# A change to a kernel

A Trainium2 kernel in raw Bass. Each change is traced through the code before it is run; then its result is given, and at the end why.

## The inputs

From the reference program:

~~~python
kernel_name = 'mk_hybrid_d2_jaxref_r8_e9aa1a'
~~~

The reference program's inputs, by name, type and shape:

~~~text
L0_attn_a_x: float32 [8, 512, 128]
L0_attn_a_Wq: float32 [128, 128]
L0_attn_a_bq: float32 [128]
L0_attn_a_Wk: float32 [128, 128]
L0_attn_a_bk: float32 [128]
L0_attn_a_Wv: float32 [128, 128]
L0_attn_a_bv: float32 [128]
L0_attn_a_Wo: float32 [128, 128]
L0_attn_a_bo: float32 [128]
L0_attn_b_W_qkv: float32 [128, 384]
L0_attn_b_u_qkv: float32 [384]
L0_attn_b_sigma_qkv: float32 [1]
L0_attn_b_W_proj: float32 [128, 128]
L0_attn_b_u_proj: float32 [128]
L0_attn_b_sigma_proj: float32 [1]
L0_ffn_Wr: float32 [128, 8]
L0_ffn_W1: float32 [8, 128, 512]
L0_ffn_W2: float32 [8, 512, 128]
L1_attn_a_norm1_w: float32 [128]
L1_attn_a_norm2_w: float32 [128]
L1_attn_a_g_wq: float32 [128, 128]
L1_attn_a_g_kv_down: float32 [128, 32]
L1_attn_a_g_k_up: float32 [32, 32]
L1_attn_a_g_v_up: float32 [32, 32]
L1_attn_a_g_wo: float32 [128, 128]
L1_attn_a_l_wq: float32 [128, 128]
L1_attn_a_l_wk: float32 [128, 32]
L1_attn_a_l_wv: float32 [128, 32]
L1_attn_a_l_wo: float32 [128, 128]
L1_attn_b_Wu: float32 [256, 128]
L1_attn_b_bu: float32 [256]
L1_attn_b_Wv: float32 [256, 128]
L1_attn_b_bv: float32 [256]
L1_attn_b_Wo: float32 [128, 256]
L1_attn_b_bo: float32 [128]
L1_attn_b_zero: float32 [8, 1]
L1_attn_b_pos: float32 [8, 255]
L1_ffn_qweights: int32 [6, 128, 128]
L1_ffn_scales: float32 [6, 128, 8]
L1_ffn_biases: float32 [6, 128]
L1_ffn_lora_a: float32 [6, 32, 128]
L1_ffn_lora_b: float32 [6, 128, 32]
L1_ffn_ln_gamma: float32 [3, 128]
L1_ffn_ln_beta: float32 [3, 128]
~~~

## The kernel

This version passes the check below. Parts that the changes do not touch are left out, as marked.

~~~python
from contextlib import ExitStack
import numpy as np
import concourse.bass as bass
from concourse import mybir
F32 = mybir.dt.float32
BF16 = mybir.dt.bfloat16
FP16 = mybir.dt.float16
I32 = mybir.dt.int32
U32 = mybir.dt.uint32
ALU = mybir.AluOpType
ACT = mybir.ActivationFunctionType
AX = mybir.AxisListType
P = 128
B, S = 8, 512
T = S // P
# ... lines 16 to 26 left out
        self.sem, self.per, self.lead = sem, per, lead
    def at(self, n, c=None):
        c = self.per if c is None else c
        return n * self.per + (self.lead * self.per + c)
# ... lines 31 to 39 left out
    def at(self, n, p, c=None):
        c = self.per if c is None else c
        return n * (self.per // 2) + (self.lead * self.per + c - p * (self.per // 2))
# ... lines 43 to 50 left out
    def sb(self, name, shape, dt):
        return self.ctx.enter_context(self.nc.sbuf_tensor(f"{self.name}_{name}", shape, dt))
    def counter(self, name, per=1, lead=0):
        self.sems.append(self.ctx.enter_context(self.nc.semaphore(f"{self.name}_{name}")))
        s = Signal(self.sems[-1], per, lead)
        if lead:
            self.credits.append(s)
        return s
# ... lines 59 to 61 left out
        for sem in s.sems if lead else []:
# ... lines 63 to 88 left out
def tiles(n):
    return bass.ds(n * T, T)
def keep_awake(pe, k, o, times, start=True):
    for _ in range(times):
        pe.matmul(o, k.nothing, k.onesb.unsqueeze(1).to_broadcast([P, T, P]), start=start, stop=True, skip_group_check=True)
# ... lines 94 to 103 left out
class Norm:
    PER = {"layer": 2, "rms": 4, "layer_rms": 4}
    def __init__(self, st, res, eps, kind, second=None, second_steps=0, keep=None, out=None):
# ... lines 107 to 122 left out
    def stats(self, dve, n, p):
        steps = Steps(dve, self.stats_done, n)
        for j in range(T):
            ins = dve.bn_stats(self.sums[:, p, j, :], self.res[:, bass.ds(n * T + j, 1), :].rearrange("p a b -> p (a b)"))
        steps.did(ins)
        steps.settle()
        for j in range(T):
            ins = dve.bn_aggr(self.mv[:, p, j, :], self.sums[:, p, j, :])
        steps.did(ins)
        steps.end()
# ... lines 133 to 139 left out
        steps = Steps(pool, self.pool_steps, n)
# ... lines 141 to 158 left out
    def first_out(self, n, p, j):
        if self.keep is None:
            return self.out[:, p, j, :]
        return self.keep[:, bass.ds(n * T + j, 1), :].rearrange("p a b -> p (a b)")
    def apply(self, dve, n, p, free, free_at):
# ... lines 164 to 168 left out
        for j in range(T):
            x = self.res[:, bass.ds(n * T + j, 1), :].rearrange("p a b -> p (a b)")
# ... lines 171 to 183 left out
class Feed:
    def __init__(self, st, k, norm, turned_bank):
        self.norm, self.k, self.bank = norm, k, turned_bank
# ... lines 187 to 189 left out
    def vector(self, dve, n, p):
        self.norm.apply(dve, n, p, self.turned, self.turned.at(n - 2))
        self.norm.stats(dve, n + 1, 1 - p)
# ... lines 193 to 199 left out
    def scalar(self, act, n, p, users, users_at):
        if self.norm.out2 is not None:
            self.norm.apply_second(act, n, p, self.turned, self.turned.at(n - 2))
        act.wait_ge(self.turned.sem, self.turned.at(n))
# ... lines 204 to 210 stand in the diff
    def routed(m):
        return 0 <= m < B - 1
    with Stage(nc, "lin") as st:
        bank = [k.ps[:, i, :] for i in range(8)]
        ps_x, ps_q, ps_kv, ps_sum, ps_out = bank[0], bank[1], k.ps[:, 2:4, :], bank[4], bank[7]
# ... lines 216 to 258 left out
        def _(sp):
            derived.load_first(sp)
# ... lines 261 to 266 stand in the diff
                pool.wait_ge(stats_done.sem, stats_done.at(n))
                need(pool, powered, powered.at(n - 1))
# ... lines 269 to 275 left out
            derived.clear_rows(pool)
            pool.memset(minus_half[:, :], -0.5).then_inc(ones_set.sem, 1)
            pool.wait_ge(ones_set.sem, 1)
            derived.rest_rows(pool)
# ... lines 280 to 284 left out
            derived.wait_first(pool)
# ... lines 286 to 288 left out
            for n in range(2, STEP_COUNT):
                scatters = 2 * T if 0 <= n - 4 < route.full else 0
                if scatters:
                    route.number(pool, n - 4)
                for i in range(scatters // 2):
                    route.scatter(pool, n - 4, i)
                if routed(n - 2):
# ... lines 296 to 301 stand in the diff
                act.wait_ge(powered.sem, powered.at(n))
                need(act, x_turned, x_turned.at(n - 2))
                for j in range(T):
                    ins = act.activation(entry[:, n % 2, j, :], k.x[:, n * T + j, :], ACT.Identity, bias=shift[:, n, j:j + 1],
                                         scale=rstd[:, n, j:j + 1])
                ins.then_inc(normed.sem, 1)
# ... lines 308 to 311 left out
            def exponent_q(n):
                act.wait_ge(q_ready.sem, q_ready.at(n))
                need(act, phi, phi.at(n - 1, 2))
                act.activation(eq[:, :], ps_q, ACT.Exp, bias=k.bq).then_inc(eq_ready.sem, 1)
# ... lines 316 to 322 left out
            def copy_quotients(n):
                act.wait_ge(q_turned.sem, q_turned.at(n))
                need(act, out_ready, out_ready.at(n - 2))
                act.activation(aT[:, n % 2, :], ps_sum, ACT.Copy).then_inc(aT_ready.sem, 1)
            derived.split_rows(act)
            apply(0)
            derived.wait_first(act)
            for n in range(STEP_COUNT):
                if n < B:
                    copy_xT(n)
                if routed(n - 3):
                    route.apply(act, n - 3)
                if n < B:
                    exponent_q(n)
                if routed(n - 4):
                    route.exponent(act, n - 4)
# ... lines 339 to 341 left out
                if n + 1 < B:
                    apply(n + 1)
# ... lines 344 to 350 left out
        def _(pe):
# ... lines 352 to 357 left out
            def project(n):
# ... lines 359 to 362 left out
                pe.matmul(ps_q, k.WqT, xT[:, n % 2, :], start=True, stop=True).then_inc(q_ready.sem, 1)
# ... lines 364 to 369 left out
            def sums(n):
# ... lines 371 to 373 left out
                for j in range(T):
                    ins = pe.matmul(ps_sum[:, 0:QUOT], phik[:, n % 2, j, :], vone[:, n % 2, j, :], start=(j == 0), stop=(j == T - 1))
# ... lines 376 to 382 left out
            def output(n):
                pe.wait_ge(divided.sem, divided.at(n))
                for j in range(T):
                    ins = pe.transpose(ps_sum[:, j * P:(j + 1) * P], quot[:, j, :], k.ident)
# ... lines 387 to 393 left out
            derived.wait_first(pe)
            derived.wait_rows(pe)
            pe.wait_ge(ones_set.sem, 3)
            for n in range(STEP_COUNT):
# ... lines 398 to 403 left out
                if routed(n - 4):
                    route.rank(pe, n - 4, ps_x)
# ... lines 406 to 413 left out
                if routed(n - 3):
                    last = min(n, B - 1)
# ... lines 416 to 421 stand in the diff
                derived.wait_x(dve, n)
                need(dve, stats_done, stats_done.at(n - 1))
                for j in range(T):
                    ins = dve.bn_stats(bn[:, j, :], k.x[:, n * T + j, :])
                ins.then_inc(stats_done.sem, 1)
                dve.wait_ge(stats_done.sem, stats_done.at(n, 1))
                for j in range(T):
                    ins = dve.bn_aggr(mv[:, n, j, :], bn[:, j, :])
                ins.then_inc(stats_done.sem, 1)
            def phi_q(n):
                dve.wait_ge(eq_ready.sem, eq_ready.at(n))
                need(dve, phi, phi.at(n - 1))
                dve.tensor_scalar(rq[:, :], ps_q, k.bq, 0.0, ALU.add, ALU.max).then_inc(phi.sem, 1)
# ... lines 435 to 445 left out
            def mask(n):
                dve.wait_ge(sums_ready.sem, sums_ready.at(n))
                need(dve, numden_ready, numden_ready.at(n - 2))
                dve.tensor_tensor(kvbd[:, n % 2, :], ps_sum[:, 0:QUOT], k.headmask2, ALU.mult).then_inc(masked.sem, 1)
# ... lines 450 to 466 left out
            for n in range(4):
                stats(n)
            derived.wait_first(dve)
            for n in range(STEP_COUNT):
                if 0 <= n - 2 < B:
                    add(n - 2)
                if routed(n - 4):
                    route.read_logits(dve, n - 4, ps_q)
                if n in (1, 2):
                    stats(2 * n + 2)
                    stats(2 * n + 3)
# ... lines 478 to 485 left out
                if routed(n - 4):
                    route.gates(dve, n - 4)
                    route.aim(dve, n - 4, ps_x)
# ... lines 489 to 491 left out
                    phi_k(n)
# ... lines 493 to 500 stand in the diff
REGION = REGION_TILES * P
RING = 12
EXACT = 2 * NT
STEPS = EXACT + E - 1
IDLE = STEPS - EXACT
SORTED_ROWS = E * REGION + IDLE * P
# ... lines 507 to 510 left out
class Routing:
    def __init__(self, st, k, depth, idle, full):
        self.st, self.k, self.depth, self.idle, self.full = st, k, depth, idle, full
        self.sure = full * 2 * T - (E - 1)
        self.row = st.sb("row", [P, depth, T, 2, ROW], F32)
# ... lines 516 to 536 left out
        self.fill = st.sb("fill", [P, E + idle, ROW], F32)
# ... lines 538 to 547 left out
        self.steps = st.counter("route_steps", 13)
        self.ranks_ready = st.counter("ranks_ready")
        self.dest_set = st.counter("dest_set")
        self.scattered = [Signal(k.rows_scattered[p], 2 * T * 16, k.batches_scattered[p]) for p in range(depth)]
        for m in range(B):
# ... lines 553 to 558 stand in the diff
    def early_tiles(self, st):
        self.edge_i = st.sb("edge_i", [1, 2, E], I32)
# ... lines 561 to 572 left out
        self.expert_of = st.sb("expert_of", [1, STEPS], I32)
        self.tile_of = st.sb("tile_of", [1, STEPS], I32)
    def rest_tiles(self, st):
        after = STEPS - self.sure
# ... lines 577 to 599 left out
    def stats(self, dve, m):
        if m > 0:
            dve.wait_ge(self.powered.sem, self.powered.at(m - 1))
        for j in range(T):
            ins = dve.bn_stats(self.bn[:, j, :], self.k.x[:, m * T + j, :])
        ins.then_inc(self.stats_done.sem, 1)
        dve.wait_ge(self.stats_done.sem, self.stats_done.at(m, 1))
        for j in range(T):
            ins = dve.bn_aggr(self.mv[:, j, :], self.bn[:, j, :])
        ins.then_inc(self.stats_done.sem, 1)
        dve.wait_ge(self.stats_done.sem, self.stats_done.at(m, 2))
        dve.tensor_scalar(self.tmp[:, :], self.mv[:, :, 1], 1e-5, None, ALU.add)
        dve.tensor_scalar(self.minus_mean[:, :], self.mv[:, :, 0], -1.0, None, ALU.mult).then_inc(self.stats_done.sem, 1)
# ... lines 613 to 619 left out
    def apply(self, act, m):
        act.wait_ge(self.powered.sem, self.powered.at(m))
        self.gone(act, m - self.depth)
        for j in range(T):
            ins = act.activation(self.row[:, m % self.depth, j, 0, 0:P], self.k.x[:, m * T + j, :], ACT.Identity, bias=self.shift[:, j:j + 1],
                                 scale=self.rstd[:, j:j + 1])
        ins.then_inc(self.normed.sem, 1)
# ... lines 627 to 644 left out
    def read_logits(self, dve, m, bank):
        dve.wait_ge(self.logits_ready.sem, self.logits_ready.at(m))
        if m > 0:
            dve.wait_ge(self.steps.sem, self.steps.at(m - 1))
        dve.tensor_copy(self.logit[:, :, :], bank[:, 0:T * E].rearrange("p (j e) -> p j e", j=T)).then_inc(self.steps.sem, 1)
    def choose(self, dve, m):
        self.choose_best(dve, m)
        self.choose_index(dve, m)
        self.choose_hot(dve, m)
    def choose_best(self, dve, m):
        dve.wait_ge(self.steps.sem, self.steps.at(m, self.LOGIT))
        for j in range(T):
            ins = dve.max(self.best[:, j, :], self.logit[:, j, :])
        ins.then_inc(self.steps.sem, 1)
    def choose_index(self, dve, m):
        dve.wait_ge(self.steps.sem, self.steps.at(m, self.BEST))
        for j in range(T):
            ins = dve.max_index(self.index[:, j, :], self.best[:, j, :], self.logit[:, j, :])
        ins.then_inc(self.steps.sem, 1)
        if m > 0:
            dve.wait_ge(self.e2_ready.sem, self.e2_ready.at(m - 1))
        dve.tensor_tensor(self.gap[:, :], self.best[:, :, 1], self.best[:, :, 0], ALU.subtract).then_inc(self.gap_ready.sem, 1)
    def choose_hot(self, dve, m):
        dve.wait_ge(self.steps.sem, self.steps.at(m, self.INDEX))
        dve.tensor_copy(self.indexf[:, :, :], self.index[:, :, 0:2].rearrange("p j s -> p s j")).then_inc(self.steps.sem, 1)
        dve.wait_ge(self.steps.sem, self.steps.at(m, self.NUMBER))
        iota = self.k.iota.unsqueeze(1).unsqueeze(1).to_broadcast([P, 2, T, E])
        dve.tensor_tensor(self.hot[:, :, :, :], iota, self.indexf[:, :, :].unsqueeze(3).to_broadcast([P, 2, T, E]),
                          ALU.is_equal).then_inc(self.steps.sem, 1)
        dve.wait_ge(self.steps.sem, self.steps.at(m, self.HOT))
        if m > 0:
            dve.wait_ge(self.ranks_ready.sem, self.ranks_ready.at(m - 1))
        dve.tensor_tensor(self.taken[:, 0:T, :], self.hot[:, 0, :, :], self.hot[:, 1, :, :], ALU.add).then_inc(self.steps.sem, 1)
    def exponent(self, act, m):
        act.wait_ge(self.gap_ready.sem, self.gap_ready.at(m))
        if m > 0:
            act.wait_ge(self.steps.sem, self.steps.at(m - 1, self.SECOND_GATE))
        act.activation(self.e2[:, :], self.gap[:, :], ACT.Exp).then_inc(self.e2_ready.sem, 1)
    def gates(self, dve, m):
        dve.wait_ge(self.e2_ready.sem, self.e2_ready.at(m))
        dve.tensor_scalar(self.one_plus[:, :], self.e2[:, :], 1.0, None, ALU.add).then_inc(self.steps.sem, 1)
        dve.wait_ge(self.steps.sem, self.steps.at(m, self.ONE_PLUS))
        self.gone(dve, m - self.depth)
        dve.reciprocal(self.row[:, m % self.depth, :, 0, GATE_COL], self.one_plus[:, :]).then_inc(self.steps.sem, 1)
        dve.wait_ge(self.steps.sem, self.steps.at(m, self.FIRST_GATE))
        dve.tensor_tensor(self.row[:, m % self.depth, :, 1, GATE_COL], self.e2[:, :], self.row[:, m % self.depth, :, 0, GATE_COL], ALU.mult).then_inc(self.steps.sem, 1)
    def rank(self, pe, m, bank):
        o = bank[:, 0:(T + 1) * E].rearrange("p (j e) -> p j e", e=E)
        pe.wait_ge(self.steps.sem, self.steps.at(m, self.TAKEN))
        pe.matmul(o, self.k.before, self.taken[:, :, :], start=True, stop=True)
        for d in range(1, T + 1):
            ins = pe.matmul(o[:, d:T + 1, :], self.k.onesb, self.taken[:, 0:T + 1 - d, :], start=False, stop=True, skip_group_check=True)
        ins.then_inc(self.ranks_ready.sem, 1)
    def aim(self, dve, m, bank):
# ... lines 699 to 711 left out
    def number(self, pool, m):
        pool.wait_ge(self.copied.sem, self.copied.at(m))
        pool.tensor_copy(self.row[:, m % self.depth, :, :, DEST_COL].bitcast(U32), self.k.dests[:, m * T:(m + 1) * T, :]).then_inc(self.dest_set.sem, 1)
    def scatter(self, pool, m, i):
        j, s = divmod(i, 2)
        if i == 0:
            pool.wait_ge(self.dest_set.sem, self.dest_set.at(m))
            pool.wait_ge(self.steps.sem, self.steps.at(m, self.TARGET))
        pool.indirect_dma_start(self.k.sorted_rows, bass.IndirectOffsetOnAxis(self.target[:, m % self.depth, s, j:j + 1], 0),
                                self.row[:, m % self.depth, j, s, :], None).then_inc(self.scattered[m % self.depth].sem, 16)
    def early_table(self, dve):
        placed = self.placed[0:1, self.full % 2, :]
        done, sure = self.early_tabled.sem, self.sure
        dve.wait_ge(self.steps.sem, self.steps.at(self.full - 1, self.PLACED))
# ... lines 726 to 753 left out
        dve.tensor_tensor(self.tile_of[:, 0:sure], self.skip_f[:, :], self.k.steps[0:1, 0:sure], ALU.add).then_inc(done, 1)
        dve.wait_ge(done, 15)
    REST_PARTS = 9
    def rest_table(self, dve, part):
        placed = self.placed[0:1, B % 2, :]
        done, sure, after = self.rest_tabled.sem, self.sure, STEPS - self.sure
# ... lines 760 to 791 left out
        if part == 7:
            dve.wait_ge(done, 12)
            dve.tensor_scalar(self.expert_of[:, sure:STEPS], self.late_expert_f[:, :], float(E - 1), None, ALU.min)
            dve.tensor_reduce(self.late_skip_f[:, :], self.late_skipped[:, :, :], AX.X, ALU.add).then_inc(done, 1)
        if part == 8:
            dve.wait_ge(done, 13)
            dve.scalar_tensor_tensor(self.tile_of[:, sure:STEPS], self.late_skip_f[:, :], self.taken_early[0:1, 0:1], self.k.steps[0:1, 0:after],
                                     ALU.add, ALU.add).then_inc(done, 1)
            dve.wait_ge(done, 14)
    def all_early(self, sp):
# ... lines 802 to 807 stand in the diff
                     self.fill[:, E:E + self.idle, :]).then_inc(self.filled.sem, 16)
    def fill_end(self, eng, e):
# ... lines 810 to 812 left out
        at = eng.value_load(self.fill_at[0:1, e:e + 1], min_val=0, max_val=E * REGION - P)
        eng.dma_start(self.k.sorted_rows[bass.ds(at, P), :], self.fill[:, e, :]).then_inc(self.filled.sem, 16)
# ... lines 815 to 824 left out
                     io["W2"][e].rearrange("(c f) h -> f c h", c=C)).then_inc(loaded.sem, 16)
def experts_routed(nc, k, io, name, route, weights, derived=None):
# ... lines 827 to 833 stand in the diff
        ps_route = (bank[0], bank[2])
# ... lines 835 to 842 stand in the diff
        product = st.sb("product", [P, RING, P], F32)
        sent = [Signal(sem, 16, earlier * len(range(u, STEPS, RING))) for u, sem in enumerate(k.products_sent)]
        turned, rT_ready = st.counter("rows_turned"), st.counter("rT_ready")
        W1_ready, hid_ready = st.counter("W1_ready"), st.counter("hid_ready")
        relu_done, out_ready = st.counter("relu_done"), st.counter("out_ready")
# ... lines 848 to 854 stand in the diff
        def all_sent(eng):
            for s in range(STEPS - RING, STEPS):
# ... lines 857 to 867 stand in the diff
                        route.gone(sp, m)
# ... lines 869 to 882 stand in the diff
                    route.number(pool, m)
                route.scatter(pool, m, i)
            def send(s):
                pool.wait_ge(product_ready.sem, product_ready.at(s))
                pool.indirect_dma_start(k.products, bass.IndirectOffsetOnAxis(rows_in[:, s % RING, DEST_COL:DEST_COL + 1].bitcast(U32), 0),
                                        product[:, s % RING, :], None).then_inc(sent[s % RING].sem, 16)
            scatter()
            route.power(pool, LAST)
            for _ in range(AT_ONCE):
# ... lines 892 to 918 stand in the diff
        def _(pe):
            def turn(s):
                full = rows_loaded[s % RING]
                pe.wait_ge(full.sem, full.at(s // RING))
                need(pe, rT_ready, rT_ready.at(s - 2))
                pe.transpose(ps_turn[s % 2][:, 0:P], rows_in[:, s % RING, 0:P], k.ident).then_inc(turned.sem, 1)
# ... lines 925 to 932 left out
            def project(s):
                e = pe.value_load(expert_of[0:1, s:s + 1], min_val=0, max_val=E - 1)
                pe.wait_ge(relu_done.sem, relu_done.at(s))
                need(pe, product_ready, product_ready.at(s - 2))
                for c in range(C):
                    ins = pe.matmul(ps_out[s % 2][:, 0:P], hid[:, s % 2, c * P:(c + 1) * P],
                                    W2[:, bass.ds(e, 1), c * P:(c + 1) * P].rearrange("f a h -> f (a h)"),
                                    start=(c == 0), stop=(c == C - 1))
                ins.then_inc(out_ready.sem, 1)
            def routed_last(pe):
                pe.wait_ge(route.steps.sem, route.steps.at(LAST, route.PLACED))
            pe.wait_ge(loaded.sem, 16 * (E + 1))
# ... lines 945 to 950 stand in the diff
                    turn(s + 2)
                if s + 1 < STEPS:
                    hidden(s + 1)
# ... lines 954 to 967 stand in the diff
                dve.wait_ge(turned.sem, turned.at(s))
                need(dve, hid_ready, hid_ready.at(s - 2))
                dve.tensor_copy(rT[:, s % 2, :], ps_turn[s % 2][:, 0:P]).then_inc(rT_ready.sem, 1)
            def copy_W1(s):
                e = dve.value_load(expert_of[0:1, s:s + 1], min_val=0, max_val=E - 1)
                dve.tensor_copy(W1_now[:, s % 2, :], W1[:, bass.ds(e, 1), :].rearrange("h a f -> h (a f)")).then_inc(W1_ready.sem, 1)
            def weigh(s):
# ... lines 975 to 981 stand in the diff
                    copy_rows(s + 2)
# ... lines 983 to 1003 stand in the diff
        self.widths = [sum(w for _, _, w in seg) for seg in segs]
        self.last = max(i for i, here in enumerate(pieces) if here)
# ... lines 1006 to 1012 left out
LATENT = Plan(6, [[(0, 0, 512)], [(1, 0, 384)], [(2, 0, 256), (3, 256, 128)]], [512, 384, 512],
# ... lines 1014 to 1017 left out
PT = 4 * sum(LATENT.pitches)
# ... lines 1019 to 1027 left out
def grouped_attention(nc, k, io, entries):
# ... lines 1029 to 1033 left out
    with Stage(nc, "grp") as st:
# ... lines 1035 to 1056 left out
        pt = st.sb("pt", [P, 2, PT], F32)
# ... lines 1058 to 1087 left out
        pv_done = st.counter("pv_done", 4)
# ... lines 1089 to 1124 left out
        def _(pool):
# ... lines 1126 to 1185 left out
            def pad_v(m):
                p = m % 2
                pool.wait_ge(qkv_copied.sem, qkv_copied.at(m))
                need(pool, pv_done, pv_done.at(m - 2))
# ... lines 1190 to 1235 left out
        def _(act):
# ... lines 1237 to 1246 left out
            def drain(m, half):
                act.wait_ge(pv_done.sem, pv_done.at(m, 2 * half + 2))
# ... lines 1249 to 1254 left out
            def exponent(m, c):
                at = plan(m)
                s, r = divmod(c, at.per_slot)
                pair, seg = r % 2, r // 2
                w = at.widths[seg]
                if r == 0:
                    need(act, pv_done, pv_done.at(m, s - 1))
                act.wait_ge(scored.sem, chunks_before(m) + c + 1)
                act.activation(at.pair(pt[:, s % 2, :], pair, seg)[:, :, 0:w], ring[(chunks_before(m) + c) % 2][:, :, 0:w],
                               ACT.Exp, scale=scale).then_inc(exp_done.sem, 1)
# ... lines 1265 to 1269 left out
            for m in range(UNITS2):
                for c in range(plan(m).chunks):
                    exponent(m, c)
# ... lines 1273 to 1281 left out
            entries.apply(act, 0, 0)
            act.activation(entries.table[:, :], k.beta[:, 0:1], ACT.Gelu)
            copy_aT(UNITS2 - 1)
            for e in range(1, entries.NORMED_AHEAD):
                entries.apply(act, e, e)
        @block.tensor
        def _(pe):
# ... lines 1289 to 1349 left out
            def values(m, s, i):
# ... lines 1351 to 1363 left out
                if i == at.last:
                    ins.then_inc(pv_done.sem, 1)
# ... lines 1366 to 1425 left out
            keep_awake(pe, k, ring[0][:, 0, :], 4)
            turn_back(UNITS2 - 1)
            keep_awake(pe, k, ring[0][:, 0, :], 3)
            output(UNITS2 - 1)
            keep_awake(pe, k, ring[0][:, 0, :], 6)
        @block.vector
        def _(dve):
# ... lines 1433 to 1439 left out
            def stats(m, halves_added=0):
# ... lines 1441 to 1458 left out
            def apply(m):
                p = m % 2
                dve.wait_ge(powered.sem, powered.at(m, 2))
                src, to = of(k.x, m), of(h, m)
                for j in range(T):
                    ins = dve.tensor_scalar(to[:, j, :], src[:, j, :], mv[:, p, j, 0:1], rstd[:, p, j:j + 1], ALU.subtract, ALU.mult)
                ins.then_inc(normed.sem, 1)
# ... lines 1466 to 1533 left out
            def drain(m, half):
                dve.wait_ge(pv_done.sem, pv_done.at(m, 2 * half + 2))
# ... lines 1536 to 1559 left out
            def early_entry(e):
                dve.wait_ge(added.sem, added.at(B + e))
                entries.stats(dve, e, e)
            stats(0)
            apply(0)
            stats(1)
            add_back(2, 0)
            add_back(2, 1)
            apply(1)
# ... lines 1569 to 1572 left out
            stats(2, halves_added=2)
            low_parts(0)
            stack(0)
            apply(2)
            stats(3)
# ... lines 1578 to 1582 left out
            for m in range(B):
# ... lines 1584 to 1589 left out
                if m > 0:
                    stats(m + 3, halves_added=int(m < B - 3))
# ... lines 1592 to 1604 left out
                if m + 3 < B:
                    apply(m + 3)
                if m == B - 1:
                    stats(m + 4)
                low_parts(m + 2)
            for m in range(B, UNITS2):
# ... lines 1611 to 1615 left out
                if m + 4 < UNITS2:
                    stats(m + 4)
# ... lines 1618 to 1638 left out
def soft_attention(nc, k, io, route, weights):
# ... lines 1640 to 1653 left out
    with Stage(nc, "soft") as st:
# ... lines 1655 to 1665 left out
        pt = k.arena.rearrange("p (s c) -> p s c", s=2)
# ... lines 1667 to 1675 left out
        bank = [k.ps[:, i, :] for i in range(8)]
# ... lines 1677 to 1703 left out
        pv_done = st.counter("pv_done", 4)
# ... lines 1705 to 1758 left out
        def _(sp):
# ... lines 1760 to 1792 left out
                        for s in range(2):
                            read_products(sp, k, s, q)
# ... lines 1795 to 1800 stand in the diff
                pool.wait_ge(stats_done.sem, stats_done.at(m))
                need(pool, powered, powered.at(m - 1))
# ... lines 1803 to 1838 left out
            for n in range(B):
                for c in range(PASS):
# ... lines 1841 to 1843 left out
                    if n > 2 and c < 10 and c % 2 == 0:
                        route.scatter(pool, n - 3, 3 + c // 2)
                    if n > 1 and c == (16 if n + 1 < B else 8):
                        route.number(pool, n - 2)
                    if 1 < n < B - 1 and c in (18, 20, 22):
                        route.scatter(pool, n - 2, (c - 18) // 2)
                    if n == B - 1 and c > 8 and c % 2 == 1:
                        route.scatter(pool, n - 2, (c - 9) // 2)
# ... lines 1852 to 1858 left out
        def _(act):
# ... lines 1860 to 1870 left out
            def copy_v(m):
                act.wait_ge(v_ready.sem, v_ready.at(m))
                act.wait_ge(pads_set.sem, 3)
                need(act, pv_done, pv_done.at(m - 2))
# ... lines 1875 to 1894 left out
            def exponent(n, c):
                s, pair, seg = weights_of(c)
                w = LATENT.widths[seg]
                if c % LATENT.per_slot == 0:
                    need(act, pv_done, pv_done.at(n, s - 1))
                if n == c == 0:
                    act.wait_ge(early_back.sem, early_back.at(EARLY - 1))
                    act.wait_ge(late_back.sem, late_back.at(B - 1 - EARLY))
                act.wait_ge(weighed.sem, weighed.at(n, c + 1))
                act.activation(LATENT.pair(pt[:, s % 2, :], pair, seg)[:, :, 0:w], ring[second_turn(n, c) % RING3][:, :, 0:w],
                               ACT.Exp, scale=scale).then_inc(exp_done.sem, 1)
            def drain(n, half):
                act.wait_ge(pv_done.sem, pv_done.at(n, 2 * half + 2))
# ... lines 1908 to 1930 left out
            for n in range(B):
                for c in range(PASS):
                    exponent(n, c)
# ... lines 1934 to 1939 left out
                    if c == 5 and n > 1:
                        route.exponent(act, n - 2)
# ... lines 1942 to 1961 left out
                    if c == 22 and n > 0:
                        route.apply(act, n - 1)
# ... lines 1964 to 1970 left out
            route.exponent(act, B - 2)
            copy_aT(B - 1)
        @block.tensor
        def _(pe):
# ... lines 1975 to 2055 left out
            def values(n, s, i):
# ... lines 2057 to 2072 left out
                if i == LATENT.last:
                    ins.then_inc(pv_done.sem, 1)
# ... lines 2075 to 2104 left out
            keep_awake(pe, k, bank[0], 24)
# ... lines 2106 to 2108 left out
            keep_awake(pe, k, bank[0], 28)
# ... lines 2110 to 2113 left out
            keep_awake(pe, k, bank[0], 22)
            for d in range(PASS):
# ... lines 2116 to 2119 left out
                if 3 <= d < 15:
                    keep_awake(pe, k, bank[HALF_B], 2)
                if d >= 16:
                    keep_awake(pe, k, bank[HALF_A], 2)
# ... lines 2124 to 2126 left out
            for n in range(B):
                for c in range(PASS):
                    if c == 15 and 1 < n < B - 1:
                        pe.wait_ge(m_copied.sem, m_copied.at(n + 1, 1))
                        route.rank(pe, n - 2, bank[HALF_A])
                    if c == 7 and n == B - 1:
                        pe.wait_ge(drained.sem, drained.at(n - 1))
                        route.rank(pe, n - 2, bank[HALF_A])
# ... lines 2135 to 2173 left out
            keep_awake(pe, k, bank[1], 3)
            turn_sums(B - 1, 1)
            route.rank(pe, B - 2, bank[0])
            keep_awake(pe, k, bank[1], 3)
            turn_back(B - 1)
            keep_awake(pe, k, bank[1], 3)
            output(B - 1)
            keep_awake(pe, k, bank[1], 4)
        @block.vector
        def _(dve):
# ... lines 2184 to 2189 left out
            def stats(m):
# ... lines 2191 to 2204 left out
            def apply(m):
                dve.wait_ge(powered.sem, powered.at(m))
                need(dve, x_turned, x_turned.at(m - 2))
                for j in range(T):
                    ins = dve.tensor_scalar(entry[:, m % 2, j, :], k.x[:, m * T + j, :], mv[:, m % 2, j, 0:1], rstd[:, m % 2, j:j + 1],
                                            ALU.subtract, ALU.mult)
                ins.then_inc(normed.sem, 1)
# ... lines 2212 to 2250 left out
            stats(0)
            apply(0)
# ... lines 2253 to 2255 left out
            stats(1)
            apply(1)
            add_back(2)
            stats(2)
            rest_part(1, 0)
            rest_part(1, 1)
            apply(2)
            for d in range(PASS):
                maximum(0, d)
                if d == 20:
                    stats(3)
                if d == 13:
                    split_maxima(0, 0)
            for n in range(B):
                for c in range(PASS):
                    if n > 1 and c == 2:
                        route.read_logits(dve, n - 2, bank[HALF_B])
# ... lines 2273 to 2307 left out
            route.read_logits(dve, B - 2, bank[HALF_B])
            route.choose(dve, B - 2)
            divide(B - 1, 1)
            route.gates(dve, B - 2)
            route.aim(dve, B - 2, bank[0])
            add(B - 1)
class Entries:
    DEPTH, AHEAD, NORMED_AHEAD = 4, 4, 3
    def __init__(self, st, k):
        self.st, self.k = st, k
# ... lines 2318 to 2329 left out
    def stats(self, dve, e, b):
        if e > 0:
            dve.wait_ge(self.stats_done.sem, self.stats_done.at(e - 1))
        for j in range(T):
            ins = dve.bn_stats(self.bn[:, j, :], self.k.x[:, b * T + j, :])
        ins.then_inc(self.stats_done.sem, 1)
        dve.wait_ge(self.stats_done.sem, self.stats_done.at(e, 1))
        if e >= self.DEPTH:
            dve.wait_ge(self.powered.sem, self.powered.at(e - self.DEPTH))
        for j in range(T):
            ins = dve.bn_aggr(self.mv[:, e % self.DEPTH, j, :], self.bn[:, j, :])
        ins.then_inc(self.stats_done.sem, 1)
# ... lines 2342 to 2357 left out
    def apply(self, act, e, b):
        i = e % self.DEPTH
        act.wait_ge(self.powered.sem, self.powered.at(e))
        for j in range(T):
            ins = act.activation(self.rows[:, i, j, :], self.k.x[:, b * T + j, :], ACT.Identity, bias=self.shift[:, i, j:j + 1],
                                 scale=self.rstd[:, i, j:j + 1])
        ins.then_inc(self.normed.sem, 1)
def tail(nc, k, out, entries):
# ... lines 2366 to 2401 left out
    with Stage(nc, "tail") as st:
        bank = [k.ps[:, i, :] for i in range(8)]
# ... lines 2404 to 2436 left out
        stats = st.counter("unit_stats", 2)
# ... lines 2438 to 2463 left out
        def _(pool):
# ... lines 2465 to 2468 left out
            def unit_power(i):
                pool.wait_ge(stats.sem, stats.at(i))
# ... lines 2471 to 2519 left out
        def _(act):
            def apply(e, b):
                if e >= entries.DEPTH:
                    act.wait_ge(bank_set.sem, use["in", in_order[e - entries.DEPTH]])
                entries.apply(act, e, b)
# ... lines 2525 to 2556 left out
            for t in range(FIRST, END):
# ... lines 2558 to 2565 left out
                if t + 3 in enters and entry_no[enters[t + 3]] >= entries.NORMED_AHEAD:
                    apply(entry_no[enters[t + 3]], enters[t + 3][1])
# ... lines 2568 to 2574 left out
        def _(pe):
# ... lines 2576 to 2633 left out
            for t in range(FIRST, END):
# ... lines 2635 to 2641 left out
                if unit_at(t + 1):
                    if t < 3:
                        keep_awake(pe, k, ps_uv[0], 3)
# ... lines 2645 to 2660 left out
        def _(dve):
            counts = [0] * FEAT
            def entry_stats(e, f, b):
                if f == 1:
                    dve.wait_ge(bank_read.sem, use["mixed", b])
                entries.stats(dve, e, b)
            def unit_stats(i):
                dve.wait_ge(first_ready.sem, first_ready.at(i))
                need(dve, stats, stats.at(i - 1))
                for j in range(T):
                    ins = dve.bn_stats(sums[:, j, :], ps_y[i % Y][:, j * P:(j + 1) * P])
                ins.then_inc(stats.sem, 1)
                dve.wait_ge(stats.sem, stats.at(i, 1))
# ... lines 2674 to 2676 left out
                ins.then_inc(stats.sem, 1)
# ... lines 2678 to 2746 left out
for _name, _width in [("ident", P), ("WqT", P), ("WkvT", 2 * P), ("WoT", P), ("bq", 1), ("headmask2", P + H), ("Wr", E),
                      ("region", E), ("region_tiles", E), ("not_after", E * E), ("steps", STEPS), ("iota", E),
# ... lines 2749 to 2764 left out
def setup(nc, k, ctx, io):
    def sb(name, shape, dt):
        return ctx.enter_context(nc.sbuf_tensor(name, shape, dt))
    k.x = sb("x", [P, NT, P], F32)
    k.ps = ctx.enter_context(nc.psum_tensor("ps", [P, 8, 512], F32))
# ... lines 2770 to 2775 left out
    k.before = sb("before", [P, P], BF16)[:, :]
    k.expert_layers = 0
    k.rows_scattered = [ctx.enter_context(nc.semaphore(f"rows_scattered{p}")) for p in range(3)]
# ... lines 2779 to 2784 stand in the diff
    k.products = nc.dram_tensor("products", [PRODUCT_ROWS, P], F32, kind="Internal").ap()
    k.Wqkv_s = sb("Wqkv_s", [P, 3 * P], F32)
# ... lines 2787 to 2824 left out
    k.steps = w["steps"]
# ... lines 2826 to 2836 left out
class Derived:
# ... lines 2838 to 2879 left out
        self.steps = st.counter("derived_steps", 16)
# ... lines 2881 to 2922 left out
    def pool_at(self, pool, s):
        if s == 16:
            pool.wait_ge(self.half_set.sem, 1)
            pool.wait_ge(self.steps.sem, 5)
            pool.tensor_tensor(self.rv[:, :], self.vn[:, :], self.minus_half[:, :], ALU.pow).then_inc(self.rooted.sem, 1)
        if s == 22:
            pool.wait_ge(self.steps.sem, 9)
            pool.tensor_tensor(self.rw[:, :], self.ss[:, :], self.minus_half[:, :], ALU.pow).then_inc(self.rooted.sem, 1)
    def scalar_at(self, act, s):
        a = self.ATTENTION
        if s == 33:
            act.wait_ge(self.row_steps.sem, 3)
            act.activation(self.k.rows[0:1, a:ROW_W], self.row[:, a:ROW_W], ACT.Copy).then_inc(self.late_parts.sem, 1)
        if s == 35:
            act.wait_ge(self.row_steps.sem, 4)
            act.activation(self.part[:, a:ROW_W], self.rest[:, 0, a:ROW_W], ACT.Copy).then_inc(self.late_parts.sem, 1)
            act.activation(self.k.rows[32:33, a:ROW_W], self.rest[:, 0, a:ROW_W], ACT.Copy)
        if s == 37:
            act.wait_ge(self.row_steps.sem, 5)
            act.activation(self.k.rows[64:65, a:ROW_W], self.rest[:, 1, a:ROW_W], ACT.Copy).then_inc(self.late_parts.sem, 1)
# ... lines 2943 to 2982 left out
    def vector_at(self, dve, s):
        k, o, steps, products = self.k, self.narrow, self.steps.sem, self.products.sem
# ... lines 2985 to 3068 left out
def hybrid_kernel(nc, io, out, stages=None):
    todo = STAGES if stages is None else stages
    k = Kept()
    with ExitStack() as ctx:
# ... lines 3073 to 3075 left out
        with Stage(nc, "route1") as st:
# ... lines 3077 to 3082 left out
            derived = Derived(st, k, io)
            linear_attention(nc, k, io, route, weights, derived)
            experts_routed(nc, k, io, "moe1", route, weights, derived)
# ... lines 3086 to 3099 left out
def laid_out(i):
# ... lines 3101 to 3133 left out
    packs = {
# ... lines 3135 to 3150 left out
        "not_after": same(np.tril(np.ones((E, E), np.float32))), "steps": same(np.arange(STEPS, dtype=np.float32)),
# ... lines 3152 to 3180 left out
def kernel(**inputs):
# ... lines 3182 to 3187 left out
    for name, a in laid_out(inputs).items():
        a = _np.ascontiguousarray(a)
        arrays[f"in_{name}"] = a
        io[name] = nc.dram_tensor(f"in_{name}", a.shape, _mybir.dt.from_np(a.dtype), kind="ExternalInput").ap()
# ... lines 3192 to 3195 left out
~~~

## The check

Each version is built for the chip and then run in the instruction-level simulator with its race detector on. The run must end, and the outputs must be finite and agree with the reference within bounds. A version can fail by a data race, a semaphore race, a deadlock, NaN or inf, wrong values, a read of memory that it has not written, or a refusal by the build. The simulator fills memory that was never written with NaN and refuses most reads of bytes that still belong to an earlier tile.

## Change 1, to the kernel above

~~~diff
--- before.py
+++ after.py
@@ -204,7 +204,7 @@
         act.wait_ge(users.sem, users_at)
         act.activation(self.xT[:, p, :], self.bank, ACT.Copy).then_inc(self.xT_ready.sem, 1)
 def linear_attention(nc, k, io, route, weights, derived):
-    STEP_COUNT = B + 3
+    STEP_COUNT = B + 2
     def need(eng, signal, value):
         if value > 0:
             eng.wait_ge(signal.sem, value)
@@ -261,6 +261,7 @@
             load_weights(sp, io, weights.W1, weights.W2, weights.loaded)
             derived.load_rest(sp)
             route.fill_idle(sp)
+            route.fetch_ahead(sp)
         @block.gpsimd
         def _(pool):
             def power(n):
@@ -296,6 +297,9 @@
                     route.power(pool, n - 2)
                 for i in range(scatters // 2, scatters):
                     route.scatter(pool, n - 4, i)
+            route.number(pool, route.full)
+            for i in range(route.scattered_ahead):
+                route.scatter(pool, route.full, i)
         @block.scalar
         def _(act):
             def apply(n):
@@ -416,6 +420,7 @@
                     pe.wait_ge(eq_ready.sem, eq_ready.at(last))
                     pe.wait_ge(phi.sem, phi.at(last, 1))
                     route.gate(pe, n - 3, ps_q)
+            keep_awake(pe, k, ps_sum, 6)
         @block.vector
         def _(dve):
             def stats(n):
@@ -493,8 +498,9 @@
                 if routed(n - 2):
                     dve.wait_ge(added.sem, added.at(n - 2))
                     route.stats(dve, n - 2)
-                if n == route.full + 4:
+                if n == route.full + 3:
                     route.early_table(dve)
+            route.read_logits(dve, B - 2, ps_q)
 ROW = P + 2
 GATE_COL, DEST_COL = P, P + 1
 REGION_TILES = NT + 1
@@ -553,6 +559,9 @@
             k.batches_scattered[m % depth] += 1
         self.ends_set = st.counter("ends_set")
         self.filled = st.counter("filled", 16)
+        self.rows_in = k.rows_in
+        self.rows_loaded = [st.counter(f"rows_loaded{u}", 16) for u in range(RING)]
+        self.scattered_ahead = T if full < B - 2 else 0
         self.early_tabled = st.counter("early_table_steps", self.EARLY_STEPS)
         self.rest_tabled = st.counter("rest_table_steps", self.REST_STEPS)
     EARLY_STEPS, REST_STEPS = 15, 14
@@ -802,6 +811,15 @@
         for m in range(self.full - self.depth, self.full):
             self.gone(sp, m)
         sp.wait_ge(self.early_tabled.sem, self.EARLY_STEPS)
+    FETCHED_AHEAD = 4
+    def fetch(self, sp, s):
+        at = sp.value_load(self.tile_of[0:1, s:s + 1], min_val=0, max_val=SORTED_ROWS // P - 1)
+        tile = self.k.sorted_rows.rearrange("(t p) f -> t p f", p=P)[bass.ds(at, 1)].rearrange("a p f -> (a p) f")
+        sp.dma_start(self.rows_in[:, s % RING, :], tile).then_inc(self.rows_loaded[s % RING].sem, 16)
+    def fetch_ahead(self, sp):
+        self.all_early(sp)
+        for s in range(self.FETCHED_AHEAD):
+            self.fetch(sp, s)
     def fill_idle(self, sp):
         sp.wait_ge(self.set_up.sem, 5)
         sp.dma_start(self.k.sorted_rows[E * REGION:SORTED_ROWS, :].rearrange("(t p) f -> p t f", p=P),
@@ -827,7 +845,9 @@
     earlier, k.expert_layers = k.expert_layers, k.expert_layers + 1
     FULL, SURE = route.full, route.sure
     LAST = B - 1
-    AT_ONCE = 4
+    BATCH6 = FULL < LAST - 1
+    AT_ONCE = 3 if BATCH6 else 4
+    CHOSEN = 6 if BATCH6 else 4
     with Stage(nc, name) as st:
         bank = [k.ps[:, i, :] for i in range(8)]
         ps_turn, ps_hid, ps_out = bank[3:5], bank[5:7], (bank[7], bank[1])
@@ -835,8 +855,7 @@
         W1, W2, loaded = weights.W1, weights.W2, weights.loaded
         route.rest_tiles(st)
         expert_of, tile_of = route.expert_of, route.tile_of
-        rows_in = st.sb("rows_in", [P, RING, ROW], F32)
-        rows_loaded = [st.counter(f"rows_loaded{u}", 16) for u in range(RING)]
+        rows_in, rows_loaded = route.rows_in, route.rows_loaded
         rT = st.sb("rT", [P, 2, P], F32)
         W1_now = st.sb("W1_now", [P, 2, F], F32)
         hid = st.sb("hid", [P, 2, F], F32)
@@ -848,7 +867,6 @@
         product_ready = st.counter("product_ready")
         st.sems += route.st.sems
         block = st.block(drain_pool=False)
-        sorted_tiles = k.sorted_rows.rearrange("(t p) f -> t p f", p=P)
         def need(eng, signal, value):
             if value > 0:
                 eng.wait_ge(signal.sem, value)
@@ -857,11 +875,7 @@
                 eng.wait_ge(sent[s % RING].sem, sent[s % RING].at(s // RING))
         @block.sync
         def _(sp):
-            def fetch(s):
-                at = sp.value_load(tile_of[0:1, s:s + 1], min_val=0, max_val=SORTED_ROWS // P - 1)
-                sp.dma_start(rows_in[:, s % RING, :], sorted_tiles[bass.ds(at, 1)].rearrange("a p f -> (a p) f")).then_inc(rows_loaded[s % RING].sem, 16)
-            route.all_early(sp)
-            for s in range(STEPS):
+            for s in range(route.FETCHED_AHEAD, STEPS):
                 if s == SURE:
                     route.all_filled(sp)
                     for m in range(B - route.depth, B):
@@ -869,14 +883,18 @@
                     sp.wait_ge(route.rest_tabled.sem, route.REST_STEPS)
                 if s >= RING:
                     sp.wait_ge(sent[s % RING].sem, sent[s % RING].at(s // RING - 1))
-                fetch(s)
+                route.fetch(sp, s)
                 if 20 <= s < 20 + E:
                     route.fill_end(sp, s - 20)
             all_sent(sp)
             read_products(sp, k, 0, 0)
         @block.gpsimd
         def _(pool):
-            waiting = [(m, i) for m in range(FULL, B) for i in range(2 * T)]
+            waiting = [(m, i) for m in range(FULL, B) for i in range(2 * T)][route.scattered_ahead:]
+            def may_scatter(s):
+                if BATCH6:
+                    return s % 3 != 1 and s > 4
+                return s % 3 == 2 and (waiting[0][0] < LAST or s > 10)
             def scatter():
                 m, i = waiting.pop(0)
                 if i == 0:
@@ -892,27 +910,30 @@
                 scatter()
             for s in range(STEPS):
                 send(s)
-                if s % 3 != 1 and waiting and (waiting[0][0] < LAST or s > 10):
+                if waiting and may_scatter(s):
                     scatter()
                 if derived:
-                    derived.pool_at(pool, s)
+                    derived.pool_at(pool, s - 3)
         @block.scalar
         def _(act):
             def relu(s):
                 act.wait_ge(hid_ready.sem, hid_ready.at(s))
                 need(act, out_ready, out_ready.at(s - 2))
                 act.activation(hid[:, s % 2, :], ps_hid[s % 2], ACT.Relu).then_inc(relu_done.sem, 1)
-            route.apply(act, LAST)
             for s in range(STEPS):
                 relu(s)
                 if s == 0:
+                    route.apply(act, LAST)
+                if s == 1:
                     route.repeat(act, LAST)
-                if s == 1:
+                if s == 2:
                     route.copy_xT(act, LAST, ps_route[0])
-                if s == 6:
+                if s == 2 and BATCH6:
+                    route.exponent(act, LAST - 1)
+                if s == CHOSEN + 3:
                     route.exponent(act, LAST)
                 if derived:
-                    derived.scalar_at(act, s)
+                    derived.scalar_at(act, s - 3)
             all_sent(act)
             read_products(act, k, 1, 0)
         @block.tensor
@@ -945,6 +966,7 @@
             pe.wait_ge(route.early_tabled.sem, route.EARLY_STEPS)
             turn(0)
             turn(1)
+            keep_awake(pe, k, bank[7], 4)
             hidden(0)
             for s in range(STEPS):
                 if s + 2 < STEPS:
@@ -954,14 +976,18 @@
                 if s == SURE:
                     pe.wait_ge(route.rest_tabled.sem, route.REST_STEPS)
                 project(s)
-                if s == 0:
+                if s == 1:
                     route.turn(pe, LAST, ps_route[0])
-                if s == 2:
+                if s == 2 and BATCH6:
+                    route.rank(pe, LAST - 1, ps_route[1])
+                if s == (5 if BATCH6 else 3):
+                    if BATCH6:
+                        pe.wait_ge(route.steps.sem, route.steps.at(LAST - 1))
                     route.gate(pe, LAST, ps_route[1])
-                if s == 6:
+                if s == CHOSEN + 3:
                     route.rank(pe, LAST, ps_route[0])
                 if derived:
-                    derived.tensor_at(pe, s, routed_last)
+                    derived.tensor_at(pe, s - 3, routed_last)
         @block.vector
         def _(dve):
             def copy_rows(s):
@@ -975,7 +1001,6 @@
                 dve.wait_ge(out_ready.sem, out_ready.at(s))
                 dve.tensor_scalar(product[:, s % RING, :], ps_out[s % 2][:, 0:P], rows_in[:, s % RING, GATE_COL:GATE_COL + 1], None,
                                   ALU.mult).then_inc(product_ready.sem, 1)
-            route.stats(dve, LAST)
             dve.wait_ge(loaded.sem, 16 * (E + 1))
             for s in range(-2, STEPS):
                 if s + 2 < STEPS:
@@ -983,21 +1008,32 @@
                     copy_W1(s + 2)
                 if s >= 0:
                     weigh(s)
-                if s == 3:
+                if s == -1:
+                    route.stats(dve, LAST)
+                if BATCH6:
+                    if s == 0:
+                        route.choose_best(dve, LAST - 1)
+                        route.choose_index(dve, LAST - 1)
+                    if s == 1:
+                        route.choose_hot(dve, LAST - 1)
+                    if s == 3:
+                        route.gates(dve, LAST - 1)
+                    if s == 4:
+                        route.aim(dve, LAST - 1, ps_route[1])
+                if s == CHOSEN:
                     route.read_logits(dve, LAST, ps_route[1])
                     route.choose_best(dve, LAST)
-                if s == 4:
+                if s == CHOSEN + 1:
                     route.choose_index(dve, LAST)
-                if s == 5:
+                if s == CHOSEN + 2:
                     route.choose_hot(dve, LAST)
-                if s == 8:
+                if s == CHOSEN + 5:
                     route.gates(dve, LAST)
-                if s == 9:
                     route.aim(dve, LAST, ps_route[0])
-                if 11 <= s < 11 + route.REST_PARTS:
-                    route.rest_table(dve, s - 11)
+                if CHOSEN + 7 <= s < CHOSEN + 7 + route.REST_PARTS:
+                    route.rest_table(dve, s - CHOSEN - 7)
                 if derived:
-                    derived.vector_at(dve, s)
+                    derived.vector_at(dve, s - 3)
 class Plan:
     def __init__(self, per_slot, segs, pitches, pieces):
         self.per_slot, self.chunks, self.segs, self.pitches, self.pieces = per_slot, 4 * per_slot, segs, pitches, pieces
@@ -1795,6 +1831,7 @@
             sp.wait_ge(weighed.sem, weighed.at(B - 2))
             sp.wait_ge(m_rows[1].sem, m_rows[1].at(B - 1))
             load_weights(sp, io, weights.W1, weights.W2, weights.loaded)
+            route.fetch_ahead(sp)
         @block.gpsimd
         def _(pool):
             def power(m):
@@ -2779,6 +2816,7 @@
     k.batches_scattered = [0, 0, 0]
     k.came_back = [ctx.enter_context(nc.semaphore(f"came_back{q}")) for q in range(len(BACK))]
     k.arena = sb("arena", [P, 2 * PT], F32)[:, :]
+    k.rows_in = k.arena[:, 2 * PT - RING * ROW:2 * PT].rearrange("p (u f) -> p u f", u=RING)
     k.back = k.arena[:, 0:2 * NT * P].rearrange("p (s t f) -> p s t f", s=2, t=NT)
     k.products_sent = [ctx.enter_context(nc.semaphore(f"products_sent{u}")) for u in range(RING)]
     k.sorted_rows = nc.dram_tensor("sorted_rows", [SORTED_ROWS, ROW], F32, kind="Internal").ap()
~~~

### Trace

1. Hunks in order.
 - `STEP_COUNT`: 11 becomes 10 in `linear_attention`.
 - Linear `sp`: `route.fetch_ahead(sp)` added.
 - Linear `pool`: `number(full)` and `scattered_ahead` scatters after the loop.
 - Linear `pe`: `keep_awake` on `ps_sum`, bank 4.
 - Linear `dve`: `early_table` at `full + 3`; `read_logits(B - 2, ps_q)` after the loop.
 - `Routing`: `rows_in = k.rows_in`, twelve `rows_loaded` counters moved in, `scattered_ahead`, `fetch`, `fetch_ahead`.
 - `experts_routed`: `BATCH6`, `CHOSEN`, `AT_ONCE`; own `rows_in` gone; the loop starts at 4; scatter pacing; act, PE and DVE schedules moved; `derived` shifted by 3.
 - `soft_attention` `sp`: `route.fetch_ahead(sp)` after `load_weights`.
 - `setup`: `k.rows_in` is the last `RING * ROW` columns of `k.arena`.

2. Linear step range. n runs 0..9. `routed(n - 4)` reaches m = 5 and `routed(n - 3)` reaches m = 6. Batch 6 gets its gate at n = 9 and its choice moves to the experts under `BATCH6 = FULL < 6`. The value of `full` for this route is in a line left out. The new code is consistent with 5, and `scattered_ahead` would then be 4. With 5, `early_table` runs at n = 8, after `aim(4)` in the same iteration, and waits `steps.at(4, PLACED)`. It reads `placed[.., 5 % 2]`, and is finished (`dve.wait_ge(done, 15)`) before DVE issues later aims. This closes for 5.

3. Pool in linear. At n = 8 it scatters batch 4; at n = 9, n - 4 = 5 is not below 5. Then `number(5)` runs, and scatters i = 0..3 wait `steps.at(5, TARGET)` (at i = 0), given by `aim(5)` at n = 9 on DVE. In the experts `waiting` drops four entries and starts at (5, 4), so `number(5)` is not repeated. One scatter plus `AT_ONCE` = 3 finishes batch 5.

4. Does batch 6 deadlock in the experts? `read_logits(6)` waits `logits_ready.at(6)`, given by PE at n = 9. DVE chooses at s = 0 and 1, PE ranks into bank 2 after `project(2)`, act takes `exponent(6)` after `relu(2)`, DVE gates at 3 and aims at 4. PE waits for `steps.at(6)` after `project(5)`. DVE s = 4 needs nothing of PE later than `turn(6)`, issued by PE at s = 4, and `out_ready(4)`. No cycle.

5. Batch 7 there. Gate after `project(5)`, logits read at s = 6, index 7, hot 8, rank on PE at 9, act exponent at 9, DVE gates and aim at 11. Pool takes s = 5, 6, 8, 9, 11, 12, 14, 15 for batch 6 and 17, 18, 20, 21, 23, 24, 26, 27 for batch 7. `SURE` is 5 * 8 - 7 = 33 if E is 8, so all are issued before step 33. `rest_table` occupies s = 13..21. Bank 2 is written by rank 6 and then by gate 7, which the wait on `steps.at(LAST - 1)` holds behind the aim's read.

6. Is `route.stats` at s = -1 too late for power? Pool issues one scatter, then waits in `power(LAST)`. DVE reaches s = -1 after copies of rows 0 and 1, which need only loads already issued. Act does `relu(0)` first, which needs PE `hidden(0)`, independent of pool. It closes.

7. Without `BATCH6` (the soft route; its pass scatters batches 0..5 whole, so full = 6): 16 scatters, 5 at the start, then s = 2, 5, 8 for batch 6, and 11, 14, .., 32 for batch 7. `number(7)` comes at s = 11, and `aim(7)` at `CHOSEN + 5` = 9. `SURE` is 41. It closes.

8. `keep_awake` in linear writes bank 4 after the last output work. The readers are `mask` and `copy_quotients`. The wait on `aT_ready` belongs to PE lines left out, and the output product needs `aT`, so that read is presumably already waited for. In the experts the warm matmuls go to bank 7 before `project(0)` on the same queue; the Trainium skill (TensorE page) has matmuls complete in program order, and `project` starts with `start=(c == 0)`.

9. Placement of `rows_in`. The printed pitches 512, 384, 512 sum to 1408, so `PT` = 5632 and the arena has 11264 columns. `ROW` = 130 and `RING * ROW` = 1560, so `rows_in` is columns 9704..11263. `k.back` ends at 2 * 32 * 128 = 8192, so `read_products` does not touch it. In linear no printed line touches the arena.

10. In soft, `pt = k.arena.rearrange("p (s c) -> p s c", s=2)`. Slot 1 is columns 5632..11263, hence `rows_in` lies wholly in `pt` slot 1, from offset 4072. `fetch_ahead` writes entries 0..3: 520 columns, offsets 4072..4591. Could those be padding? Widths are 512, 384 and 256 + 128 = 384 against pitches 512, 384, 512, so a gap has at most 128 columns. A run of 520 hits live weights under any arrangement of the pieces.

11. Who uses slot 1 last? `exponent(n, c)` writes `pt[:, s % 2]`. With six chunks a slot and 24 a pass, s = 3 is c = 18..23. In pass 7, act writes slot 1 at c = 18..23 and PE `values(7, 3, i)` reads it, finishing with the increment to `pv_done.at(7, 4)`. The fetch is safe only after that.

12. What holds SP? Before `load_weights`: `weighed.at(B - 2)`, which is pass 6, and `m_rows[1].at(B - 1)`, before the weights of pass 7 are complete. Then `all_early`: `gone` for batches 4 and 5 and `early_tabled`. `fetch` itself has no further wait except the register load. No printed wait of SP names `pv_done`.

13. Does `gone(5)` imply it? Pool issues batch 5 at n = 7 for odd c = 9..23. The last needs pool to reach c = 23; its pacing wait is left out. Scatter i waits only `dest_set` and `steps.at(5, TARGET)`, at i = 0. PE ranks batch 5 at c = 7 of pass 7, long before `values(7, 3)`. Even pacing by the last `exp_done` would order act's write, not PE's read, which follows it.

14. Does `early_tabled` imply it? It follows `aim(5)` on DVE. The printed code after the DVE loop has `read_logits(B - 2)`, `choose`, `divide(B - 1, 1)`, with no `early_table`. It sits in lines left out, between `HALF_B` work of pass 7 and these. The consumer of the last half, `divide(B - 1, 1)`, comes after it. A wait for `pv_done.at(7, 4)` before it is possible only in unseen lines.

15. Previously the first load into `rows_in` came in the experts' block, behind the stage end, into a separate tensor. Both protections go. The DMA skill page gives ordering by the completion semaphore; the Trainium architecture page says engines run independently and unsynchronised access to the same memory is a hazard. SP's DMA write into offsets 4072..4591 is unordered against PE's read of s = 3, and perhaps act's write.

16. Weighing. Routing counts and the moved batch 6 close if `full` is 5. The fault met is the soft `fetch_ahead` overwriting `pt` slot 1 while the last pass can still use it. If the detector did not stop it, values could also be wrong. The remaining doubt is the unseen pool pacing and the place of `early_table`. The forecast is a data race.

Verdict before the run: it fails with a data race (chance of passing: 27 in 100).

### Result

The version failed with a data race.

~~~text
RaceCondition: Single-core race (core 0)
WRITE(arena) without proper synchronization with prior op READ(arena) which is PE instruction #3381, but this WRITE is only synchronized with PE instructions through #3367. The current op is SDMA packets on HWDGE queue of SP (qSPDynamicHW) engines 0,1,2,3,4,5,6,7,8,9,10,11,12,13,14,15 (#340 on engine 0).
Prior Instruction I-13773 :  PE Matmult out=[dt.float32@ps_set+134912:[[4096, 32], [1, 256]]] in=[dt.float32@arena_set+9728:[[11264, 128], [1, 256]], dt.float32@soft_vpad_set+3744:[[4096, 128], [1, 32]]] start_tensor_calc=False stop_tensor_calc=True tile_size=(128, 32) tile_position=(0, 32) 
Current Instruction I-9060 :  SP DMACopy out=[dt.float32@arena_set+9704:[[11264, 128], [1, 130]], R64[SP_bcreg0_lo:SP_bcreg0_hi]] in=[dt.float32@sorted_rows_set:R[SP_tmp_9058][[130, 128], [1, 130]], R64[SP_bcreg0_lo:SP_bcreg0_hi]] queue=qSPDynamicHW mode=Copy oob_is_err=True cce_op=AluOpType.bypass single_packet=False ant_dge_precooked=True  update:S[route2_rows_loaded0]+=16
~~~

## Trying a fix

Step 11 found the fault: PE #3381 (I-13773) reads arena columns 9728..9983, `pt` slot 1, and the route2 SP copy I-9060 overwrites 9704..9833, ordered only through PE #3367. SP must wait for the last `pv_done` increment, placed after `load_weights` so the weights still load early.

~~~diff
--- before.py
+++ after.py
@@ -1832,4 +1832,5 @@
             sp.wait_ge(m_rows[1].sem, m_rows[1].at(B - 1))
             load_weights(sp, io, weights.W1, weights.W2, weights.loaded)
+            sp.wait_ge(pv_done.sem, pv_done.at(B - 1))
             route.fetch_ahead(sp)
         @block.gpsimd
~~~

`pv_done.at(B - 1)` is 7 * 4 + 4 = 32, the final count, so all PE reads of slot 1, and the act writes that they waited for, precede the four fetches. No printed SP work follows in the block, so a deadlock is unlikely. The remaining risk is a fault in the second expert layer, whose pacing also changed and which the race may have hidden; its counts closed in the trace. Chance of passing: 86 in 100.

The patched version passed the check.

The run confirms the added wait on `pv_done` and shows no further fault in the second expert layer; the patched version was not run on a chip. The patch cures the fault: the last use of slot 1 is s = 3 of pass 7, which the final count covers. It gives up the overlap of the four fetches with the last `values`. Placing `rows_in` outside `pt` would also separate them, if SBUF has room.

## Why change 1 failed

A write needs ordering behind an earlier read of the same bytes by another engine; the race message states this rule. Before the change a separate tensor and the stage end supplied it. PE completes matmuls in program order (the Trainium skill, TensorE page), so the increment on the last matmul of `values` covers the reads before it.

A chip is exposed too: engines run unsynchronised (architecture page), so a DMA landing early would replace attention weights; not run.

The trace in hindsight. The forecast was right. Steps 10 to 12 decided it. Step 9 is false in "In linear no printed line touches the arena": the added `route.fetch_ahead(sp)` there writes `rows_in`, which is the arena, columns 9704 to 10223 for four entries. Nothing printed conflicts with that write. Steps 13 and 14 rested on left-out lines (pool pacing, the place of `early_table`); the message settles that no wait before the fetch covers the read. Step 15's "perhaps act's write" stays unreported. Step 2's `full` of 5 was an inference; the patched version keeps that rescheduling and passed, so no fault was met there.

To carry over. When a buffer is moved into a shared arena and its loads are issued before the stage that uses the arena ends, list the columns of both. Where they overlap, check that each load is ordered behind the completion of the last reads and writes of those columns, directly or through another engine's wait, and not just behind the readiness of the data being loaded.
